# A change to a kernel

A Trainium2 kernel in Tile. Each change is traced through the code before it is run; then its result is given, and at the end why.

## The inputs

From the reference program:

~~~python
kernel_name = 'mk_gnn_ffn_d2_gnn_r16_6a7632'
~~~

The reference program's inputs, by name, type and shape:

~~~text
x: float32 [3125, 256]
src: int32 [50000]
dst: int32 [50000]
L0_gnn_W: float32 [256, 512]
L0_gnn_b: float32 [256]
L0_ffn_Wg: float32 [8, 256]
L0_ffn_bg: float32 [8]
L0_ffn_W1: float32 [8, 1024, 256]
L0_ffn_b1: float32 [8, 1024]
L0_ffn_W2: float32 [8, 256, 1024]
L0_ffn_b2: float32 [8, 256]
L1_gnn_W1: float32 [256, 256]
L1_gnn_W2: float32 [256, 256]
L1_gnn_b: float32 [256]
L1_ffn_router_w: float32 [8, 256]
L1_ffn_w1: float32 [8, 256, 256]
L1_ffn_b1: float32 [8, 256]
L1_ffn_w2: float32 [8, 256, 256]
L1_ffn_b2: float32 [8, 256]
~~~

## The kernel

This version passes the check below. Parts that the changes do not touch are left out, as marked.

~~~python
from contextlib import ExitStack
import concourse.bass as bass
import concourse.tile as tile
from concourse import mybir
from concourse.masks import make_identity
from concourse._compat import with_exitstack
F32 = mybir.dt.float32
F16 = mybir.dt.float16
BF16 = mybir.dt.bfloat16
I32 = mybir.dt.int32
AF = mybir.ActivationFunctionType
OP = mybir.AluOpType
AX = mybir.AxisListType
P = 128
D = 256
N = 3125
T = (N + P - 1) // P
LAST = N - (T - 1) * P
E = 50000
LA = 1
CD = (E + P - 1) // P
GE = 31
GP = GE + 1
NG = (CD + GE - 1) // GE
GC = 20
NK = (E + T * (P - 1)) // P
KC = 416
NE = 8
H = 1024
HC = H // P
# ... lines 31 to 49 stand in the diff
def groups(n, size, first=0):
    return [(a, min(a + size, n)) for a in range(first, n, size)]
def broadcast_rows(ap, n):
    return bass.AP(tensor=ap.tensor, offset=ap.offset, ap=[[0, P], [1, n]])
@with_exitstack
def gnn_ffn_kernel(ctx: ExitStack, tc: tile.TileContext, x, src_a, src_d, dst_d, dst_row,
# ... lines 56 to 58 left out
    PSUM = bass.MemoryType.PSUM
    const = ctx.enter_context(tc.tile_pool(name="const", bufs=1))
    keep = ctx.enter_context(tc.tile_pool(name="keep", bufs=1))
# ... lines 62 to 64 left out
    def bank(shape, dtype, tag, bufs=2):
        return psum.tile(shape, dtype, tag=tag, name=tag, bufs=bufs)
    X = keep.tile([P, T, D], F32)
# ... lines 68 to 74 left out
    nc.sync.dma_start(out=X[:LAST, T - 1, :], in_=x[(T - 1) * P:, :])
    ident = const.tile([P, P], F32)
    make_identity(nc, ident)
    eps = const.tile([P, 1], F32)
    nc.vector.memset(eps, EPS)
    iota_i = const.tile([P, KC], I32)
    nc.gpsimd.iota(iota_i, pattern=[[1, KC]], base=0, channel_multiplier=0)
    iota_f = const.tile([P, KC], F32)
    nc.vector.tensor_copy(iota_f, iota_i)
    iota_h = const.tile([P, KC], F16)
# ... lines 85 to 90 stand in the diff
                            pattern=[[1, NE], [-1, NE]], channel_multiplier=0)
    before = const.tile([P, NE, NE], BF16)
    nc.vector.tensor_copy(before, before_f)
    upper = const.tile([P, P], F32)
    nc.gpsimd.memset(upper, 1.0)
    nc.gpsimd.affine_select(out=upper, in_=upper, compare_op=OP.is_gt, fill=0.0, base=0,
                            pattern=[[1, P]], channel_multiplier=-1)
    upper_b = const.tile([P, P], BF16)
    nc.vector.tensor_copy(upper_b, upper)
    ones_f = const.tile([P, P], F32)
# ... lines 101 to 110 left out
    row2 = const.tile([P, 2], F32)
    nc.vector.tensor_copy(row2, rowi)
    real = const.tile([P, 1], F32)
# ... lines 114 to 123 left out
    fconst = of_first.enter_context(tc.tile_pool(name="fconst", bufs=1, side="right", reuse_waits="tile"))
# ... lines 125 to 145 left out
    with tc.tile_pool(name="edges", bufs=2) as ep:
# ... lines 147 to 156 left out
        qi = ep.tile([P, NG * GE], I32, bufs=1)
# ... lines 158 to 162 left out
        qb = ep.tile([P, NG, GP], BF16, bufs=1)
# ... lines 164 to 214 left out
        last = ep.tile([P, T], F32, bufs=1)
# ... lines 216 to 281 left out
    def top2(tp, n, score, score_exp, comb, best, sel):
        shape = [P, n, NE, NE]
        mine = score[:, :, :, None].to_broadcast(shape)
        other = score[:, :, None, :].to_broadcast(shape)
# ... lines 286 to 297 left out
        nc.vector.scalar_tensor_tensor(comb, rank, 1.5, score_exp, OP.is_lt, OP.mult)
# ... lines 299 to 301 left out
        nc.vector.tensor_reduce(total, comb, AX.X, OP.add)
        nc.vector.tensor_scalar(total, total, 1e-12, None, OP.max)
        nc.vector.reciprocal(total, total)
        nc.vector.tensor_mul(comb, comb, total[:, :, None].to_broadcast([P, n, NE]))
    class Routed:
# ... lines 307 to 312 stand in the diff
            pass
        return r
# ... lines 315 to 320 stand in the diff
        else:
            nc.vector.tensor_tensor(score, pl, bias[:, None, :].to_broadcast([P, n, NE]), OP.add)
        high = rp.tile([P, n], F32, name="high")
        nc.vector.tensor_reduce(high, score, AX.X, OP.max)
        ex = rp.tile([P, n, NE], F32, name="ex")
        nc.vector.tensor_tensor(ex, score, high[:, :, None].to_broadcast([P, n, NE]), OP.subtract)
        nc.scalar.activation(ex, ex, AF.Exp)
        comb = rp.tile([P, n, NE], F32, name="comb")
        best = rp.tile([P, n, NE], F32, name="best")
        sel = rp.tile([P, n, NE], F32, name="sel")
        if softmax_first:
            total = rp.tile([P, n], F32, name="total")
            nc.vector.tensor_reduce(total, ex, AX.X, OP.add)
            nc.vector.reciprocal(total, total)
            nc.vector.tensor_mul(ex, ex, total[:, :, None].to_broadcast([P, n, NE]))
            yield
            yield from top2(rp, n, ex, ex, comb, best, sel)
        else:
            yield
            yield from top2(rp, n, score, ex, comb, best, sel)
        if t1 == T:
            nc.vector.tensor_scalar(sel[:, n - 1, :], sel[:, n - 1, :], real, None, OP.mult)
# ... lines 343 to 350 stand in the diff
        yield
        yield
        count = rp.tile([P, NE * n], F32, name="count")
        nc.vector.tensor_copy(count, pp[:, 1].rearrange("p e t -> p (e t)"))
        upto = rp.tile([P, NE, n], F32, name="upto")
        flat = upto.rearrange("p e t -> p (e t)")
        nc.vector.tensor_tensor_scan(flat, ones_f[:, 0:1].to_broadcast([P, NE * n]), count, 0.0,
                                     OP.mult, OP.add)
        yield
        ends = upto[:, :, n - 1]
# ... lines 361 to 472 stand in the diff
        rows = ytab.shape[0]
        whole = rows // P
        zero = zeros[:, None, :].to_broadcast([P, whole, D])
        tc.keep_in_program_order(
            nc.sync.dma_start(out=ytab[:whole * P, :].rearrange("(p r) d -> p r d", p=P), in_=zero))
        if rows > whole * P:
            tc.keep_in_program_order(nc.sync.dma_start(out=ytab[whole * P:, :], in_=zeros[:rows - whole * P, :]))
    def score(sp, h, t0, t1, pl, Wt, xtab, also=None, kept=None, queue=nc.sync):
        first = HALVES[h][0]
        mv = norm_stats(lambda t: X[:, t, :], list(range(t0, t1)), "x")
# ... lines 483 to 487 left out
        for a, b in groups(t1 - t0, 2):
            pt = bank([P, 2, KD, P], F32, "tr")
# ... lines 490 to 494 left out
            for i in range(a, b):
                for k in range(KD):
                    nc.tensor.matmul(pl[:, t0 + i - first, :], hT[:, i - a, k, :], Wt[:, k, :],
                                     start=(k == 0), stop=(k == KD - 1))
        if kept is None:
            queue.dma_start(out=xtab[(t0 - first) * P:(t1 - first) * P, :].rearrange("(t p) d -> p t d", p=P),
                            in_=xn[:, :t1 - t0, :])
    def alone(dma, table, fresh=False):
        group = f"{table.name}{fresh}"
        tc.declare_no_dep(dma.ins, group=group, reason="other rows of the table")
# ... lines 505 to 617 stand in the diff
    def results(fp, h, r, ytab, t0, t1, over=False, bufs=2):
        first = HALVES[h][0]
        y2 = fp.tile([P, 2, 2, D], F32, name="y2", bufs=bufs)
        if not r.listed:
# ... lines 622 to 628 stand in the diff
        whole = min(t1, T - 1)
        if whole > t0:
            nc.sync.dma_start(out=y2[:, :whole - t0],
                              in_=ytab[2 * (t0 - first) * P:2 * (whole - first) * P, :]
                              .rearrange("(t p i) d -> p t i d", p=P, i=2))
        if t1 == T:
            nc.sync.dma_start(out=y2[:LAST, T - 1 - t0],
                              in_=ytab[2 * (T - 1 - first) * P:, :].rearrange("(p i) d -> p i d", i=2))
        return y2
# ... lines 638 to 643 left out
    def combine_all(fp, h, r, ytab, over, then=lambda t0, t1: None, bufs=2):
        for t0, t1 in groups(HALVES[h][1], 2, HALVES[h][0]):
            y2 = results(fp, h, r, ytab, t0, t1, over, bufs)
# ... lines 647 to 649 left out
    def store(t0, t1):
        whole = min(t1, T - 1)
# ... lines 652 to 660 left out
    qs = keep.tile([P, GW * P], BF16)
    cs = keep.tile([P, GW * P], BF16)
    def windows():
        with tc.tile_pool(name="windows", bufs=1, reuse_waits="tile") as wp:
# ... lines 665 to 706 left out
            of = wp.tile([P, GW, P], I32, name="w1")
# ... lines 708 to 711 left out
            low = wp.tile([P, GW, P], I32, name="w2")
# ... lines 713 to 730 left out
            for g0, g1 in groups(GW, 4):
                for dst, src in ((qs3, qf), (cs3, code)):
                    pt = bank([P, 4, P], F32, "tr")
# ... lines 734 to 737 left out
    def total_in(sp, into):
# ... lines 739 to 741 left out
        for _ in range(8):
            yield
        nc.vector.tensor_scalar(some_in, degin, 0.5, None, OP.is_gt)
        all_in = sp.tile([P, 1], F32, name="all_in")
        nc.vector.tensor_reduce(all_in, degin, AX.X, OP.add)
        yield
        yield
        pa = bank([1, 1], F32, "sb", 1)
        nc.tensor.matmul(pa, all_in, ones_f[:, 0:1], start=True, stop=True)
        yield
        nc.vector.tensor_scalar(missed, pa, -1.0, float(E), OP.mult, OP.add)
# ... lines 753 to 769 stand in the diff
            yield
        for i in range(2 * t0, 2 * t1):
            t = i // 2
            make(i + 1)
            hq, hc = hots.pop(i)
            if i % 2 == 0:
                at = hp.tile([P, T, P], BF16, name="at")
            g0 = i % 2 * n
# ... lines 778 to 784 stand in the diff
            if i % 2:
                nc.scalar.dma_start(out=atab[t], in_=at.rearrange("p i d -> p (i d)"))
    weights1 = (fW1, fb1, fW2, fb2)
    weights2 = (mw1, mb1, mw2, mb2)
    tabs1 = [tables(h, 1) for h in range(2)]
# ... lines 790 to 795 stand in the diff
                for t0, t1 in groups(b, 5, a):
                    first_layer(gp, t0, t1)
                    score(sp, h, t0, t1, pl[h], fWgt, tabs1[h][0])
                    if t0 < 10:
                        clear(tabs1[t0 // 5][1])
                if h == 0:
                    with tc.tile_pool(name="route", bufs=1, reuse_waits="tile") as rp:
                        routed1[0] = route(rp, 0, pl[0], fbgt, False, 1)
        def beside_first():
            yield from windows()
            with tc.tile_pool(name="route", bufs=1, reuse_waits="tile") as rp:
                yield from route_steps(routed1[1], rp, 1, pl[1], fbgt, False, 1)
# ... lines 808 to 814 stand in the diff
        kp = ctx.enter_context(tc.tile_pool(name="parts", bufs=1, side="right", reuse_waits="tile"))
        cp = ctx.enter_context(tc.tile_pool(name="comb1", bufs=2, side="right", reuse_waits="tile"))
        stats = kp.tile([P, T, 2], F32)
        parts = kp.tile([P, T, 3, D], BF16)
        def combine_and_split(h):
            for t0, t1 in groups(HALVES[h][1], 2, HALVES[h][0]):
                y2 = results(cp, h, routed1[h], tabs1[h][1], t0, t1)
                for _ in range(4):
# ... lines 823 to 839 left out
                    line = cp.tile([P, D], F32, name="line")
# ... lines 841 to 847 left out
                for t in range(t0, t1):
                    rest = cp.tile([P, D], F32, name="rest")
                    nc.vector.tensor_sub(rest, lines[t - t0], parts[:, t, 0, :])
                    nc.scalar.copy(parts[:, t, 1, :], rest)
                    rests.append(rest)
                yield
                yield
# ... lines 855 to 867 stand in the diff
        unfit_i = keep.tile([1, 1], I32)
        nc.vector.tensor_copy(unfit_i, unfit)
    def dense(gp, t, s, feat, some, emb, sq):
        both = gp.tile([P, 2, D], F32, name="both", bufs=2)
        nc.vector.scalar_tensor_tensor(both[:, 0, :], s, deg[:, t:t + 1], feat, OP.mult, OP.add)
        nc.vector.scalar_tensor_tensor(both[:, 1, :], s, deg[:, t:t + 1], feat, OP.mult, OP.mult)
        pt = bank([P, 2 * KD, P], F32, "tr")
        for k in range(2 * KD):
            nc.tensor.transpose(pt[:, k, :], both[:, k // KD, (k % KD) * P:(k % KD + 1) * P], ident)
        hT = gp.tile([P, 2 * KD, P], F32, name="hT4", bufs=2)
        nc.scalar.copy(hT, pt)
        po = bank([P, D], F32, "y")
        for k in range(2 * KD):
            nc.tensor.matmul(po, hT[:, k, :], (hW1t if k < KD else hW2t)[:, k % KD, :],
# ... lines 882 to 888 stand in the diff
        nc.scalar.activation(sq[:, :n], sq[:, :n], AF.Sqrt)
        nc.vector.tensor_scalar(sq[:, :n], sq[:, :n], 1e-12, None, OP.max)
        nc.vector.reciprocal(sq[:, :n], sq[:, :n])
        for t in range(t0, t1):
            nc.vector.scalar_tensor_tensor(X[:, t, :], emb[:, t - t0, :], sq[:, t - t0, :],
                                           X[:, t, :], OP.mult, OP.add)
    def plus_normed(t, xn):
        nc.gpsimd.tensor_add(X[:, t, :], X[:, t, :], xn)
    def to_the_end():
        tabs2 = [tables(h, 2, bool(h)) for h in range(2)]
        routed2 = [Routed(False), Routed()]
        with tc.tile_pool(name="ahead", bufs=6, side="right", reuse_waits="tile") as ap, \
                tc.tile_pool(name="prod", bufs=1, reuse_waits="tile") as gp:
            at = {}
            def load(t):
                if t % 8 < 6:
                    at[t] = ap.tile([P, T, P], BF16, name="at")
                else:
                    at[t] = gp.tile([P, T, P], BF16, name="at2", bufs=2)
                nc.sync.dma_start(out=at[t].rearrange("p i d -> p (i d)"), in_=atab[t])
# ... lines 909 to 915 left out
            def finish_tile(sp, t, s):
# ... lines 917 to 924 left out
                if t == t1 - 1:
# ... lines 926 to 931 left out
                    if h == 0 and t1 == HALVES[0][1]:
                        r = routed2[0]
                        with tc.tile_pool(name="route2", bufs=1, reuse_waits="tile") as rp:
# ... lines 935 to 945 left out
            with tc.tile_pool(name="score2", bufs=1, reuse_waits="tile") as sp:
                pairs = groups(T, 2)
                for n, batch in enumerate([pairs[:4]] + [[p] for p in pairs[4:]]):
# ... lines 949 to 961 left out
                    for (i0, i1), some in turns:
                        for i in range(i0, i1):
                            for a, b in some:
                                for t in range(a, b):
                                    for k in range(3):
                                        nc.tensor.matmul(sums[a][:, t - a, :], at[t][:, i, :],
# ... lines 968 to 970 left out
                        for t in range(a, b):
                            finish_tile(sp, t, sums[a][:, t - a, :])
        with tc.tile_pool(name="ffn2", bufs=3, side="right", reuse_waits="tile") as fp:
            def beside_third():
# ... lines 975 to 981 stand in the diff
                    for _ in range(3):
                        yield
                    for t in range(t0, t1):
# ... lines 985 to 1012 stand in the diff
            local = op.tile([P, KC], F32)
            dtile = op.tile([1, KC], I32)
            with tc.tile_pool(name="sort", bufs=1) as sp:
                def work(tag, dtype, n=CD):
                    return sp.tile([P, KC], dtype, tag=tag, name=tag)[:, :n]
                def sort_steps():
                    di = di_all
                    si = si_all
                    ti = work("i2", I32)
# ... lines 1022 to 1057 left out
                    ptile = bank([1, KC], F32, "tr")
# ... lines 1059 to 1117 left out
            with tc.tile_pool(name="gnn2", bufs=1) as gp:
# ... lines 1119 to 1124 left out
                        line = gp.tile([P, D + 1], F32, name="line", bufs=2)
# ... lines 1126 to 1132 left out
                for k0, k1 in groups(NK, GK):
                    _, at = nc.values_load_multi_w_load_instructions(
                        dtile[0:1, k0:k1], engines=[mybir.EngineType.DVE], min_val=0, max_val=T - 1,
                        skip_runtime_bounds_check_because="a count of tiles, held to T - 1")
                    for k in range(k0, k1):
                        g = gp.tile([P, D + 1], F32, bufs=12)
                        nc.gpsimd.indirect_dma_start(
                            out=g, out_offset=None, in_=table,
                            in_offset=bass.IndirectOffsetOnAxis(ap=idx[:, k:k + 1], axis=0))
# ... lines 1142 to 1147 left out
                for t0, t1 in groups(T, 5):
                    emb = gp.tile([P, 5, D], F32, name="emb", bufs=2)
                    sq = gp.tile([P, 5, 1], F32, name="sq", bufs=2)
                    some = gp.tile([P, 5, 1], F32, name="some", bufs=2)
                    nc.vector.tensor_scalar(some[:, :t1 - t0], acc[:, t0:t1, D:], 0.5, None, OP.is_gt)
                    for t in range(t0, t1):
                        i = t - t0
                        dense(gp, t, acc[:, t, :D], feat[:, t, :], some[:, i, :], emb[:, i, :], sq[:, i, :])
                    unit(emb, sq, t0, t1)
        tabs2 = [tables(h, 2) for h in range(2)]
        routed2 = []
        for h, (a, b) in enumerate(HALVES):
            with tc.tile_pool(name="score2", bufs=2, reuse_waits="tile") as sp, tc.tile_pool(name="route2", bufs=1, reuse_waits="tile") as rp:
                pl = bank([P, b - a, NE], F32, "sb", 1)
# ... lines 1162 to 1173 stand in the diff
    with fits_all.Else():
        to_the_end_by_edges()
def _layout(i):
    import numpy as np
    def lanes(a, n):
# ... lines 1179 to 1203 left out
def kernel(**inputs):
# ... lines 1205 to 1209 left out
    for name, a in _layout({k: np.asarray(v) for k, v in inputs.items()}).items():
        a = np.ascontiguousarray(a)
        arrays[f"in_{name}"] = a
        args.append(nc.dram_tensor(f"in_{name}", a.shape, mybir.dt.from_np(a.dtype), kind="ExternalInput").ap())
    args.append(nc.dram_tensor("out", [N, D], F32, kind="ExternalOutput").ap())
# ... lines 1215 to 1218 left out
~~~

## The check

Each version is built for the chip and then run in the instruction-level simulator with its race detector on. The run must end, and the outputs must be finite and agree with the reference within bounds. A version can fail by a data race, a semaphore race, a deadlock, NaN or inf, wrong values, a read of memory that it has not written, or a refusal by the build. The simulator fills memory that was never written with NaN and refuses most reads of bytes that still belong to an earlier tile. Tile gives a tile its slot at its first write; tiles of one tag take their slots in the order in which the code first writes them, while other ready work may be reordered; a deadlock over slots is found when the kernel is built.

## Change 1, to the kernel above

~~~diff
--- before.py
+++ after.py
@@ -31,19 +31,23 @@
 KD = D // P
 EPS = 1e-5
 assert NK <= KC
-S = 256
-SH = S // P
-HALVES = ((0, 13), (13, T))
-SETS = 16
-ALL = 20
-NL = ALL * SH
+HALVES = ((0, 14), (14, T))
+UNITS = (4, 3)
+FIXED = [NE * u for u in UNITS]
+SX = 2
+XS = 10
 def tokens(h):
     t0, t1 = HALVES[h]
     return min(t1 * P, N) - t0 * P
-assert all((2 * tokens(h) + NE * (S - 1)) // S <= ALL for h in range(2))
+def extra(h):
+    each = tokens(h) - UNITS[h] * P
+    return max(min(-(-each // (SX * P)) * m, (2 * tokens(h) - m * (UNITS[h] * P - SX * P + 1)) // (SX * P))
+               for m in range(1, NE + 1))
+assert max(extra(h) for h in range(2)) <= XS
 W = 4
 GT = P // W
 GW = (T * GT + P - 1) // P
+SG = GT // 2
 B = 32
 NB = (E - P) // B + 2
 BL = (E + B - 1) // B
@@ -85,6 +89,8 @@
     nc.vector.tensor_copy(iota_h, iota_i)
     iota_b = const.tile([P, P], BF16)
     nc.vector.tensor_copy(iota_b, iota_i[:, :P])
+    spread_g = const.tile([P, P, SG], BF16)
+    nc.vector.tensor_copy(spread_g, iota_i[:, :P, None].to_broadcast([P, P, SG]))
     before_f = const.tile([P, NE, NE], F32)
     nc.gpsimd.memset(before_f, 1.0)
     nc.gpsimd.affine_select(out=before_f, in_=before_f, compare_op=OP.is_gt, fill=0.0, base=0,
@@ -307,6 +313,11 @@
         def __init__(self, listed=True):
             self.listed = listed
             self.done = False
+            self.lists = {}
+        def column(self, c):
+            for (a, b), lists in self.lists.items():
+                if a <= c < b:
+                    return [x[:, c - a:c - a + 1] for x in lists]
     def route(*args, listed=True):
         r = Routed(listed)
         for _ in route_steps(r, *args):
@@ -315,6 +326,7 @@
     def route_steps(r, rp, h, pl, bias, softmax_first, layer):
         t0, t1 = HALVES[h]
         n = t1 - t0
+        room = float(UNITS[h] * P)
         score = rp.tile([P, n, NE], F32, name="score")
         if bias is None:
             nc.vector.tensor_copy(score, pl)
@@ -343,8 +355,8 @@
             nc.vector.tensor_scalar(best[:, n - 1, :], best[:, n - 1, :], real, None, OP.mult)
         selb = rp.tile([P, NE, n], BF16, name="selb")
         nc.vector.tensor_copy(selb, sel.rearrange("p t e -> p e t"))
-        for _ in range(3):
-            yield
+        yield
+        yield
         pp = bank([P, 2, NE, n], F32, "sa", 1)
         nc.tensor.matmul(pp[:, 0], upper_b, selb, start=True, stop=True)
         nc.tensor.matmul(pp[:, 1], all_b, selb, start=True, stop=True)
@@ -361,112 +373,131 @@
         many = rp.tile([P, NE], F32, name="many")
         nc.vector.tensor_copy(many[:, 0:1], ends[:, 0:1])
         nc.vector.tensor_sub(many[:, 1:], ends[:, 1:], ends[:, :NE - 1])
-        yield
-        manyi = rp.tile([P, NE], I32, name="manyi")
-        nc.vector.tensor_scalar(manyi, many, float(S - 1), None, OP.add)
-        nc.vector.tensor_scalar(manyi, manyi, S.bit_length() - 1, None, OP.arith_shift_right)
-        sets = rp.tile([P, NE], F32, name="sets")
-        nc.vector.tensor_copy(sets, manyi)
-        yield
-        last = rp.tile([P, NE], F32, name="last")
-        nc.vector.tensor_tensor_scan(last, ones_f[:, :NE], sets, 0.0, OP.mult, OP.add)
-        r.over = keep.tile([1, 1], F32, tag=f"over{layer}{h}", name="over")
-        nc.vector.tensor_scalar(r.over, last[0:1, NE - 1:], -float(SETS), 0.0, OP.add, OP.max)
-        yield
         shift = rp.tile([P, NE], F32, name="shift")
-        nc.vector.tensor_sub(shift, last, sets)
-        nc.vector.tensor_scalar(shift, shift, float(S), None, OP.mult)
+        nc.vector.tensor_scalar(shift, iota_f[:, :NE], room, None, OP.mult)
+        stop = rp.tile([P, NE], F32, name="stop")
+        nc.vector.tensor_scalar(stop, shift, room - 0.5, None, OP.add)
         nc.vector.tensor_sub(shift[:, 1:], shift[:, 1:], ends[:, :NE - 1])
         yield
+        extrai = rp.tile([P, NE], I32, name="extrai")
+        nc.vector.tensor_scalar(extrai, many, -room, 0.0, OP.add, OP.max)
+        nc.vector.tensor_scalar(extrai, extrai, SX * P - 1, None, OP.add)
+        nc.vector.tensor_scalar(extrai, extrai, (SX * P).bit_length() - 1, None, OP.arith_shift_right)
+        extras = rp.tile([P, NE], F32, name="extras")
+        nc.vector.tensor_copy(extras, extrai)
+        r.last = keep.tile([P, NE], F32, tag=f"last{layer}{h}", name="last")
+        nc.vector.tensor_tensor_scan(r.last, ones_f[:, :NE], extras, 0.0, OP.mult, OP.add)
+        r.over = r.last[0:1, NE - 1:]
+        yield
+        away = rp.tile([P, NE], F32, name="away")
+        nc.vector.tensor_sub(away, r.last, extras)
+        nc.vector.tensor_scalar(away, away, float(SX * P), FIXED[h] * P - 0.5, OP.mult, OP.add)
+        nc.vector.tensor_sub(away, away, stop)
         place = rp.tile([P, NE, n], F32, name="place")
         nc.vector.tensor_sub(place.rearrange("p e t -> p (e t)"), flat, count)
         nc.vector.tensor_add(place, place, pp[:, 0])
+        yield
         nc.vector.tensor_add(place, place, shift[:, :, None].to_broadcast([P, NE, n]))
-        yield
-        past = rp.tile([1, ALL, NE], F32, name="past")
-        nc.vector.tensor_tensor(past, iota_f[0:1, :ALL, None].to_broadcast([1, ALL, NE]),
-                                last[0:1, None, :].to_broadcast([1, ALL, NE]), OP.is_ge)
-        who = rp.tile([1, ALL], F32, name="who")
-        nc.vector.tensor_reduce(who, past, AX.X, OP.add)
-        r.expert = keep.tile([1, ALL], I32, tag=f"expert{layer}{h}", name="expert")
-        nc.vector.tensor_scalar(r.expert, who, float(NE - 1), None, OP.min)
-        yield
+        past = rp.tile([P, NE, n], F32, name="past")
+        nc.vector.tensor_tensor(past, place, stop[:, :, None].to_broadcast([P, NE, n]), OP.is_gt)
+        nc.vector.tensor_mul(past, past, away[:, :, None].to_broadcast([P, NE, n]))
+        nc.vector.tensor_add(place, place, past)
         one = [best, rp.tile([P, n, NE], F32, name="second")]
         nc.vector.tensor_sub(one[1], sel, best)
-        at = rp.tile([P, 2, n], F32, name="at")
-        r.weight = keep.tile([P, 2, n], F32, tag=f"weight{layer}{h}", name="weight")
+        r.at = keep.tile([P, 2, n], F32, tag=f"at{layer}{h}", name="at")
         for i in range(2):
             yield
             got = rp.tile([P, n, NE], F32, name="got")
             nc.vector.tensor_mul(got, one[i], place.rearrange("p e t -> p t e"))
-            nc.vector.tensor_reduce(at[:, i, :], got, AX.X, OP.add)
-            got = rp.tile([P, n, NE], F32, name="got")
-            nc.vector.tensor_mul(got, one[i], comb)
-            nc.vector.tensor_reduce(r.weight[:, i, :], got, AX.X, OP.add)
-        yield
-        r.weight_x = keep.tile([P, 2, n], F32, tag=f"weightx{layer}{h}", name="weight_x")
-        nc.vector.scalar_tensor_tensor(r.weight_x, at, float(SETS * S) - 0.5, r.weight, OP.is_gt, OP.mult)
+            nc.vector.tensor_reduce(r.at[:, i, :], got, AX.X, OP.add)
+        yield
+        def weights():
+            r.weight = keep.tile([P, 2, n], F32, tag=f"weight{layer}{h}", name="weight")
+            for i in range(2):
+                got = rp.tile([P, n, NE], F32, name="got")
+                nc.vector.tensor_mul(got, one[i], comb)
+                nc.vector.tensor_reduce(r.weight[:, i, :], got, AX.X, OP.add)
+                yield
+            r.weight_x = keep.tile([P, 2, n], F32, tag=f"weightx{layer}{h}", name="weight_x")
+            nc.vector.scalar_tensor_tensor(r.weight_x, r.at, FIXED[h] * P - 0.5, r.weight, OP.is_gt, OP.mult)
         if not r.listed:
-            nc.vector.tensor_sub(r.weight, r.weight, r.weight_x)
             assert t1 < T
             r.place = keep.tile([P, 2, n], I32, tag=f"place{layer}{h}", name="place")
             r.place_y = keep.tile([P, 2, n], I32, tag=f"placey{layer}{h}", name="place_y")
-            nc.vector.tensor_copy(r.place, at)
-            nc.vector.tensor_scalar(r.place_y, at, float(SETS * S - 1), None, OP.min)
+            nc.vector.tensor_copy(r.place, r.at)
+            nc.vector.tensor_scalar(r.place_y, r.at, float(FIXED[h] * P - 1), None, OP.min)
+            yield from weights()
+            nc.vector.tensor_sub(r.weight, r.weight, r.weight_x)
             r.done = True
             return
         if t1 == T:
-            away = rp.tile([P, 1], F32, name="away")
-            nc.vector.tensor_scalar(away, real, -float(NL * P), float(NL * P), OP.mult, OP.add)
-            nc.vector.tensor_scalar(at[:, :, n - 1], at[:, :, n - 1], away, None, OP.add)
+            none = rp.tile([P, 1], F32, name="none")
+            nc.vector.tensor_scalar(none, real, -float(1 << 15), float(1 << 15), OP.mult, OP.add)
+            nc.vector.tensor_scalar(r.at[:, :, n - 1], r.at[:, :, n - 1], none, None, OP.add)
+        yield from list_steps(r, rp, h, layer, 0, FIXED[h])
+        yield from weights()
+        r.done = True
+        yield
+    def list_steps(r, rp, h, layer, c0, c1):
+        t0, t1 = HALVES[h]
+        n = t1 - t0
+        nl = c1 - c0
         ati = rp.tile([P, 2, n], I32, name="ati")
-        nc.vector.tensor_copy(ati, at)
+        nc.vector.tensor_copy(ati, r.at)
         qi = rp.tile([P, 2, n], I32, name="qi")
         nc.vector.tensor_scalar(qi, ati, P - 1, None, OP.bitwise_and)
         qb = rp.tile([P, 2, n], BF16, name="qb")
         nc.vector.tensor_copy(qb, qi)
         nc.vector.tensor_scalar(qi, ati, 7, None, OP.arith_shift_right)
         cb = rp.tile([P, 2, n], BF16, name="cb")
-        nc.vector.tensor_copy(cb, qi)
+        nc.vector.tensor_scalar(cb, qi, -float(c0), None, OP.add)
         cols = []
         for i in range(2):
             yield
-            lane = rp.tile([P, n, P], BF16, name=f"lane{i}")
-            for a, b in groups(n, 7):
-                nc.vector.tensor_tensor(lane[:, a:b], qb[:, i, a:b, None].to_broadcast([P, b - a, P]),
-                                        iota_b[:, None, :].to_broadcast([P, b - a, P]), OP.is_equal)
-                yield
-            col = rp.tile([P, n, 2, NL], BF16, name=f"col{i}")
-            nc.vector.tensor_tensor(col[:, :, 1, :], cb[:, i, :, None].to_broadcast([P, n, NL]),
-                                    iota_b[:, None, :NL].to_broadcast([P, n, NL]), OP.is_equal)
-            nc.vector.tensor_tensor(col[:, :, 0, :], col[:, :, 1, :],
-                                    iota_b[:, 1:n + 1, None].to_broadcast([P, n, NL]), OP.mult)
-            nc.vector.tensor_scalar(col[:, :, 1, :], col[:, :, 1, :], row2[:, i:i + 1], None, OP.mult)
+            lane = rp.tile([P, P, n], BF16, name=f"lane{i}")
+            nc.vector.tensor_tensor(lane, qb[:, i, None, :].to_broadcast([P, P, n]), spread_g[:, :, :n], OP.is_equal)
+            yield
+            col = rp.tile([P, 2, nl, n], BF16, name=f"col{i}")
+            nc.vector.tensor_tensor(col[:, 1], cb[:, i, None, :].to_broadcast([P, nl, n]), spread_g[:, :nl, :n],
+                                    OP.is_equal)
+            nc.vector.tensor_tensor(col[:, 0], col[:, 1],
+                                    iota_b[:, None, 1:n + 1].to_broadcast([P, nl, n]), OP.mult)
+            nc.vector.tensor_scalar(col[:, 1], col[:, 1], row2[:, i:i + 1], None, OP.mult)
             cols.append((lane, col))
-        for _ in range(3):
-            yield
-        pt = bank([P, 2, NL], F32, "sa", 1)
+        for _ in range(2):
+            yield
+        pt = bank([P, 2, nl], F32, "sa", 1)
         for i, (lane, col) in enumerate(cols):
             for t in range(n):
-                nc.tensor.matmul(pt, lane[:, t, :], col[:, t], start=(i + t == 0), stop=(i + t == n))
-            yield
-        yield
-        low = rp.tile([P, NL], F32, name="low")
+                nc.tensor.matmul(pt, lane[:, :, t], col[:, :, :, t], start=(i + t == 0), stop=(i + t == n))
+            yield
+        yield
+        low = rp.tile([P, nl], F32, name="low")
         nc.vector.tensor_scalar(low, pt[:, 1, :], -float(2 * P), None, OP.add)
-        which = rp.tile([P, NL], F32, name="which")
+        which = rp.tile([P, nl], F32, name="which")
         nc.vector.scalar_tensor_tensor(which, pt[:, 0, :], float(2 * P), low, OP.mult, OP.add)
-        r.put = keep.tile([P, NL], I32, tag=f"put{layer}{h}", name="put")
-        r.take = keep.tile([P, NL], I32, tag=f"take{layer}{h}", name="take")
-        whole = rp.tile([P, NL], I32, name="whole")
+        put = keep.tile([P, nl], I32, tag=f"put{layer}{h}{c0}", name="put")
+        take = keep.tile([P, nl], I32, tag=f"take{layer}{h}{c0}", name="take")
+        whole = rp.tile([P, nl], I32, name="whole")
         nc.vector.tensor_scalar(whole, which, 0.0, None, OP.max)
-        nc.vector.tensor_scalar(r.take, whole, 1, None, OP.arith_shift_right)
-        none = rp.tile([P, NL], F32, name="none")
+        nc.vector.tensor_scalar(take, whole, 1, None, OP.arith_shift_right)
+        none = rp.tile([P, nl], F32, name="no")
         nc.vector.tensor_scalar(none, pt[:, 0, :], 0.5, float(1 << 20), OP.is_lt, OP.mult)
-        nc.vector.tensor_tensor(r.put, which, none, OP.max)
-        r.done = True
-        yield
+        nc.vector.tensor_tensor(put, which, none, OP.max)
+        r.lists[c0, c1] = (take, put)
+    def extra_sets(rp, h, r, layer):
+        past = rp.tile([1, XS, NE], F32, name="xpast")
+        nc.vector.tensor_tensor(past, iota_f[0:1, :XS, None].to_broadcast([1, XS, NE]),
+                                r.last[0:1, None, :].to_broadcast([1, XS, NE]), OP.is_ge)
+        who = rp.tile([1, XS], F32, name="who")
+        nc.vector.tensor_reduce(who, past, AX.X, OP.add)
+        r.expert = keep.tile([1, XS], I32, tag=f"expert{layer}{h}", name="expert")
+        nc.vector.tensor_scalar(r.expert, who, float(NE - 1), None, OP.min)
+        if r.listed:
+            for _ in list_steps(r, rp, h, layer, FIXED[h], FIXED[h] + XS * SX):
+                pass
     def tables(h, layer, listed=True):
-        rows = ((HALVES[h][1] - HALVES[h][0]) * P, 2 * tokens(h)) if listed else (ALL * S, ALL * S)
+        rows = ((HALVES[h][1] - HALVES[h][0]) * P, 2 * tokens(h)) if listed else ((FIXED[h] + XS * SX) * P,) * 2
         return (dram.tile([rows[0], D], F32, name=f"xtab{layer}{h}{int(listed)}"),
                 dram.tile([rows[1], D], F32, name=f"ytab{layer}{h}{int(listed)}"))
     def clear(ytab):
@@ -505,113 +536,139 @@
         tc.add_to_no_dep_group(group, dma.ins)
     ENGINES = {mybir.EngineType.PE, mybir.EngineType.DVE, mybir.EngineType.Activation,
                mybir.EngineType.Pool, mybir.EngineType.SP}
-    def experts(fp, sets, routed, tabs, weights, nh, act, ahead, beside=(), fresh=False, early=0):
+    def fixed(h):
+        return [(h, e, None) for e in range(NE)]
+    def extras_of(h):
+        return [(h, None, x) for x in range(XS)]
+    def load_weights(fp, weights, nh, e, got, part):
         W1, b1, W2, b2 = weights
+        if part == 0:
+            w1 = fp.tile([P, KD, nh * P], F32, name="w1")
+            nc.sync.dma_start(out=w1, in_=W1[e].rearrange("e (k p) h -> p (e k) h", p=P))
+            bt = fp.tile([P, 1, nh], F32, name="bt", bufs=3)
+            nc.sync.dma_start(out=bt, in_=b1[:, e, :])
+            got += [w1, bt]
+        else:
+            w2 = fp.tile([P, nh, D], F32, name="w2")
+            nc.sync.dma_start(out=w2, in_=W2[e].rearrange("e (c p) d -> p (e c) d", p=P))
+            b2t = fp.tile([P, D], F32, name="b2t", bufs=3)
+            nc.sync.dma_start(out=b2t, in_=b2[e, :].to_broadcast([P, D]))
+            got += [w2, b2t]
+    def experts(fp, sets, routed, tabs, weights, nh, act, beside=(), fresh=False, early=0, loaded=None,
+                now=None, room=8):
         lead = 2 if nh > 2 else 3
         beside = list(beside)
-        who, loaded, taken, turned = {}, {}, {}, {}
+        loaded = {} if loaded is None else loaded
+        who, turned = {}, {}
+        taken = {}
+        at = [0, 0]
+        todo = []
+        for k, (h, e, x) in enumerate(sets):
+            first, n = (UNITS[h] * e, UNITS[h]) if x is None else (FIXED[h] + SX * x, SX)
+            todo += [(k, first + j, j, n) for j in range(n)]
+        def units(k):
+            h, e, x = sets[k]
+            return (UNITS[h] * e, UNITS[h]) if x is None else (FIXED[h] + SX * x, SX)
         def slot():
             for b in beside:
                 next(b, None)
         def expert(k):
-            h, s = sets[k]
-            if (h, s) not in who:
-                mine = [i for g, i in sets if g == h]
+            h, e, x = sets[k]
+            if x is None:
+                return slice(e, e + 1)
+            if (h, x) not in who:
+                mine = [i for g, _, i in sets if g == h and i is not None]
                 _, regs = nc.values_load_multi_w_load_instructions(
                     routed[h].expert[0:1, mine[0]:mine[-1] + 1], engines=[mybir.EngineType.SP],
                     min_val=0, max_val=NE - 1,
                     skip_runtime_bounds_check_because="a count of experts, held to NE - 1")
                 who.update({(h, i): v for i, v in zip(mine, regs)})
-            return bass.ds(who[h, s], 1)
-        def load1(k):
-            if k < len(sets):
-                e = expert(k)
-                w1 = fp.tile([P, KD, nh * P], F32, name="w1")
-                nc.sync.dma_start(out=w1, in_=W1[e].rearrange("e (k p) h -> p (e k) h", p=P))
-                bt = fp.tile([P, 1, nh], F32, name="bt", bufs=3)
-                nc.sync.dma_start(out=bt, in_=b1[:, e, :])
-                loaded[k] = [w1, bt]
-        def load2(k):
-            if k < len(sets):
-                e = expert(k)
-                w2 = fp.tile([P, nh, D], F32, name="w2")
-                nc.sync.dma_start(out=w2, in_=W2[e].rearrange("e (c p) d -> p (e c) d", p=P))
-                b2t = fp.tile([P, D], F32, name="b2t", bufs=3)
-                nc.sync.dma_start(out=b2t, in_=b2[e, :].to_broadcast([P, D]))
-                loaded[k] += [w2, b2t]
-        def take(upto, most):
-            while len(taken) < len(sets) and most:
-                k = len(taken)
-                if k >= (upto if routed[sets[k][0]].listed else upto - ahead + 3):
-                    return
-                h, s = sets[k]
+            return bass.ds(who[h, x], 1)
+        def load(k, part):
+            if k < len(sets) and len(loaded.setdefault(k, [])) == 2 * part:
+                load_weights(fp, weights, nh, expert(k), loaded[k], part)
+        def take(most):
+            while most and at[0] < len(todo):
+                k, c, j, n = todo[at[0]]
+                h = sets[k][0]
                 if not routed[h].done:
                     return
                 if not routed[h].listed:
-                    g = fp.tile([P, SH, D], F32, name="rows", bufs=4)
-                    nc.sync.dma_start(out=g, in_=tabs[h][0][s * S:(s + 1) * S, :].rearrange("(j p) d -> p j d", p=P))
-                    taken[k] = [g[:, j, :] for j in range(SH)]
-                    most -= 1
+                    if k >= len(turned) + 3:
+                        return
+                    g = fp.tile([P, max(UNITS), D], F32, name="rows", bufs=4)
+                    nc.sync.dma_start(out=g[:, :n], in_=tabs[h][0][c * P:(c + n) * P, :].rearrange("(j p) d -> p j d", p=P))
+                    taken[k] = [g[:, i, :] for i in range(n)]
+                    at[0] += n
                     continue
-                taken[k] = []
-                for j in range(SH):
-                    c = s * SH + j
-                    g = fp.tile([P, D], F32, name="g", bufs=SH * ahead)
-                    nc.gpsimd.indirect_dma_start(
-                        out=g, out_offset=None, in_=tabs[h][0],
-                        in_offset=bass.IndirectOffsetOnAxis(ap=routed[h].take[:, c:c + 1], axis=0))
-                    taken[k].append(g)
+                if at[0] >= at[1] + room:
+                    return
+                g = fp.tile([P, D], F32, name="g", bufs=room)
+                nc.gpsimd.indirect_dma_start(
+                    out=g, out_offset=None, in_=tabs[h][0],
+                    in_offset=bass.IndirectOffsetOnAxis(ap=routed[h].column(c)[0], axis=0))
+                taken.setdefault(k, []).append(g)
+                at[0] += 1
                 most -= 1
         def turn(k):
             if k < len(sets):
-                px = bank([P, KD, S], F32, "tr")
-                for j in range(SH):
-                    for i in range(KD):
-                        nc.tensor.transpose(px[:, i, j * P:(j + 1) * P], taken[k][j][:, i * P:(i + 1) * P], ident)
-                turned[k] = fp.tile([P, KD, S], F32, name="xs", bufs=2)
-                nc.vector.tensor_copy(turned[k], px)
+                n = units(k)[1]
+                turned[k] = fp.tile([P, KD, max(UNITS) * P], F32, name="xs", bufs=1)
+                for i in range(KD):
+                    px = bank([P, max(UNITS), P], F32, "tr")
+                    for j in range(n):
+                        nc.tensor.transpose(px[:, j, :], taken[k][j][:, i * P:(i + 1) * P], ident)
+                    nc.vector.tensor_copy(turned[k][:, i, :n * P], px[:, :n].rearrange("p j l -> p (j l)"))
+                at[1] += n
         with tc.manual_schedule(engines=ENGINES):
             for _ in range(early):
                 slot()
-            take(1 + ahead, 1)
+            take(units(0)[1])
             for k in range(lead):
-                load1(k)
-                load2(k)
-            take(1 + ahead, ahead)
+                load(k, 0)
+                load(k, 1)
+            take(room)
             turn(0)
-            for k, (h, s) in enumerate(sets):
+            for k, (h, e, x) in enumerate(sets):
+                if now is not None:
+                    now[0] = k
+                c0, n = units(k)
                 w1, bt, w2, b2t = loaded[k]
-                hid = fp.tile([P, nh, S], F32, name="hid", bufs=2)
+                hid = fp.tile([P, nh, max(UNITS) * P], F32, name="hid", bufs=2 if nh == 2 else 1)
                 for c in range(nh):
-                    ph = bank([P, 2, S], F32, "big")
+                    ph = bank([P, max(UNITS) * P], F32, "big")
                     for i in range(KD):
-                        nc.tensor.matmul(ph[:, 0, :], w1[:, i, c * P:(c + 1) * P], turned[k][:, i, :],
+                        nc.tensor.matmul(ph[:, :n * P], w1[:, i, c * P:(c + 1) * P], turned[k][:, i, :n * P],
                                          start=(i == 0), stop=(i == KD - 1))
-                    nc.scalar.activation(hid[:, c, :], ph[:, 0, :], act, bias=bt[:, 0, c:c + 1])
+                        if i == 0 or nh == 2:
+                            slot()
+                    nc.scalar.activation(hid[:, c, :n * P], ph[:, :n * P], act, bias=bt[:, 0, c:c + 1])
                     slot()
-                load1(k + lead)
+                load(k + lead, 0)
                 turn(k + 1)
-                take(k + 2 + ahead, 3)
+                take(1)
                 slot()
-                ys = fp.tile([P, SH, D], F32, name="ys", bufs=3)
-                for j in range(SH):
+                if not routed[h].listed:
+                    ys = fp.tile([P, max(UNITS), D], F32, name="ys", bufs=2)
+                for j in range(n):
                     py = bank([P, D], F32, "y")
                     for c in range(nh):
                         nc.tensor.matmul(py, hid[:, c, j * P:(j + 1) * P], w2[:, c, :],
                                          start=(c == 0), stop=(c == nh - 1))
-                        if c == nh // 2 and nh > 2:
+                        if c % 2 and c < nh - 1:
                             slot()
-                    nc.vector.tensor_add(ys[:, j, :], py, b2t)
+                    y = fp.tile([P, D], F32, name="y", bufs=4) if routed[h].listed else ys[:, j, :]
+                    nc.vector.tensor_add(y, py, b2t)
                     if routed[h].listed:
-                        c = s * SH + j
                         alone(nc.gpsimd.indirect_dma_start(
-                            out=tabs[h][1], out_offset=bass.IndirectOffsetOnAxis(ap=routed[h].put[:, c:c + 1], axis=0),
-                            in_=ys[:, j, :], in_offset=None, bounds_check=2 * tokens(h) - 1, oob_is_err=False),
+                            out=tabs[h][1], out_offset=bass.IndirectOffsetOnAxis(ap=routed[h].column(c0 + j)[1], axis=0),
+                            in_=y, in_offset=None, bounds_check=2 * tokens(h) - 1, oob_is_err=False),
                             tabs[h][1], fresh)
+                    take(1)
                     slot()
-                load2(k + lead)
+                load(k + lead, 1)
                 if not routed[h].listed:
-                    nc.sync.dma_start(out=tabs[h][1][s * S:(s + 1) * S, :].rearrange("(j p) d -> p j d", p=P), in_=ys)
+                    nc.sync.dma_start(out=tabs[h][1][c0 * P:(c0 + n) * P, :].rearrange("(j p) d -> p j d", p=P), in_=ys[:, :n])
             for b in beside:
                 for _ in b:
                     pass
@@ -622,7 +679,7 @@
             for t in range(t0, t1):
                 for i in range(2):
                     nc.gpsimd.indirect_dma_start(
-                        out=y2[:, t - t0, i, :], out_offset=None, in_=ytab if over else ytab[:SETS * S, :],
+                        out=y2[:, t - t0, i, :], out_offset=None, in_=ytab if over else ytab[:FIXED[h] * P, :],
                         in_offset=bass.IndirectOffsetOnAxis(
                             ap=(r.place if over else r.place_y)[:, i, t - first:t - first + 1], axis=0))
             return y2
@@ -753,17 +810,15 @@
         yield
     def count_edges(hp, t0, t1):
         C = W * T
-        n = GT // 2
+        n = SG
         hots = {}
         def make(i):
             if i < 2 * t1:
                 mine = slice(i * n, (i + 1) * n)
-                hq = hp.tile([P, n, P], BF16, name="hq")
-                nc.vector.tensor_tensor(hq, qs[:, mine, None].to_broadcast([P, n, P]),
-                                        iota_b[:, None, :].to_broadcast([P, n, P]), OP.is_equal)
-                hc = hp.tile([P, n, C], BF16, name="hc")
-                nc.vector.tensor_tensor(hc, cs[:, mine, None].to_broadcast([P, n, C]),
-                                        iota_b[:, None, :C].to_broadcast([P, n, C]), OP.is_equal)
+                hq = hp.tile([P, P, n], BF16, name="hq")
+                nc.vector.tensor_tensor(hq, qs[:, None, mine].to_broadcast([P, P, n]), spread_g, OP.is_equal)
+                hc = hp.tile([P, C, n], BF16, name="hc")
+                nc.vector.tensor_tensor(hc, cs[:, None, mine].to_broadcast([P, C, n]), spread_g[:, :C, :], OP.is_equal)
                 hots[i] = hq, hc
         make(2 * t0)
         for _ in range(4):
@@ -778,7 +833,7 @@
             for g in range(0, n, 4):
                 pa = bank([P, 4, T, W], F32, "sb" if g % 8 else "sa", 1)
                 for j in range(4):
-                    nc.tensor.matmul(pa[:, j], hq[:, g + j, :], hc[:, g + j, :], start=True, stop=True)
+                    nc.tensor.matmul(pa[:, j], hq[:, :, g + j], hc[:, :, g + j], start=True, stop=True)
                 nc.scalar.copy(at[:, :, W * (g0 + g):W * (g0 + g + 4)].rearrange("p i (g w) -> p i g w", w=W),
                                pa.rearrange("p g i w -> p i g w"))
                 yield
@@ -790,6 +845,10 @@
     routed1 = [None, Routed()]
     into = keep.tile([P, GW, W], F32)
     with tc.tile_pool(name="ffn", bufs=2, reuse_waits="tile") as fp:
+        loaded1 = {k: [] for k in range(2)}
+        for k in range(2):
+            for part in range(2):
+                load_weights(fp, weights1, HC, slice(k, k + 1), loaded1[k], part)
         with tc.tile_pool(name="gnn", bufs=2, reuse_waits="tile") as gp, tc.tile_pool(name="score", bufs=2, reuse_waits="tile") as sp:
             pl = [bank([P, b - a, NE], F32, ("sa", "sb")[h], 1) for h, (a, b) in enumerate(HALVES)]
             for h, (a, b) in enumerate(HALVES):
@@ -808,7 +867,7 @@
             with tc.tile_pool(name="onehots", bufs=2, reuse_waits="tile") as hp:
                 yield from total_in(hp, into)
                 yield from count_edges(hp, 0, T)
-            for _ in range((SETS + 1) * 13 - steps[0]):
+            while now[0] <= NE:
                 yield
             yield from combine_and_split(0)
         of_first.close()
@@ -855,13 +914,9 @@
                 for t in range(t0, t1):
                     nc.gpsimd.tensor_sub(parts[:, t, 2, :], rests[t - t0], parts[:, t, 1, :])
                 yield
-        steps = [0]
-        def counted(work):
-            for _ in work:
-                steps[0] += 1
-                yield
-        experts(fp, [(h, s) for h in range(2) for s in range(SETS)], routed1, tabs1, weights1, HC, AF.Relu, 4,
-                [counted(beside_first())])
+        now = [0]
+        experts(fp, fixed(0) + fixed(1), routed1, tabs1, weights1, HC, AF.Relu, [beside_first()],
+                loaded=loaded1, now=now)
         unfit = keep.tile([1, 1], F32)
         nc.vector.tensor_add(unfit, routed1[0].over, routed1[1].over)
         nc.vector.tensor_add(unfit, unfit, missed)
@@ -882,7 +937,7 @@
                              start=(k == 0), stop=(k == 2 * KD - 1))
         nc.vector.scalar_tensor_tensor(emb, po, some, hbt, OP.mult, OP.add)
         nc.vector.scalar_tensor_tensor(emb, emb, 0.01, emb, OP.mult, OP.max)
-        junk = gp.tile([P, D], F32, name="junk", bufs=2)
+        junk = gp.tile([P, D], F32, name="junk", bufs=1)
         nc.scalar.activation(junk, emb, AF.Square, accum_out=sq)
     def unit(emb, sq, t0, t1):
         n = t1 - t0
@@ -975,7 +1030,7 @@
                 with tc.tile_pool(name="route3", bufs=1, reuse_waits="tile") as rp:
                     yield from route_steps(routed2[1], rp, 1, state["pl"], None, True, 2)
             def beside_fourth():
-                for _ in range((SETS + 1) * 5 + 3):
+                while now2[0] <= NE:
                     yield
                 for t0, t1 in groups(HALVES[0][1], 2):
                     y2 = results(cp, 0, routed2[0], tabs2[0][1], t0, t1)
@@ -985,28 +1040,31 @@
                         combine(0, routed2[0].weight, y2, t0, t)
                         yield
                     store(t0, t1)
-            experts(fp, [(h, s) for h in range(2) for s in range(SETS)], routed2, tabs2, weights2, KD, AF.Gelu,
-                    8, [beside_third(), beside_fourth()], early=3)
+            now2 = [0]
+            experts(fp, fixed(0) + fixed(1), routed2, tabs2, weights2, KD, AF.Gelu,
+                    [beside_third(), beside_fourth()], early=3, now=now2, room=12)
             with tc.tile_pool(name="last", bufs=1, reuse_waits="tile") as lp:
                 combine_all(lp, 1, routed2[1], tabs2[1][1], False, store, 6)
             over = small.tile([1, 1], F32, name="over2")
             nc.vector.tensor_add(over, routed2[0].over, routed2[1].over)
             over_i = small.tile([1, 1], I32, name="over_i")
             nc.vector.tensor_copy(over_i, over)
-        more = nc.values_load(over_i[0:1, 0:1], min_val=0, max_val=2 * (ALL - SETS),
-                              skip_runtime_bounds_check_because="sets over SETS, of two halves")
+        more = nc.values_load(over_i[0:1, 0:1], min_val=0, max_val=2 * XS,
+                              skip_runtime_bounds_check_because="extra sets of two halves")
         with tc.If(more > 0):
             with tc.tile_pool(name="ffn2", bufs=3, reuse_waits="tile") as fp:
                 for h in range(2):
-                    experts(fp, [(h, s) for s in range(SETS, ALL)], routed2, tabs2, weights2, KD, AF.Gelu, 4,
-                            fresh=True)
+                    with tc.tile_pool(name="route4", bufs=1, reuse_waits="tile") as rp:
+                        extra_sets(rp, h, routed2[h], 2)
+                    experts(fp, extras_of(h), routed2, tabs2, weights2, KD, AF.Gelu, fresh=True)
                     combine_all(fp, h, routed2[h], tabs2[h][1], True, store)
     def to_the_end_by_edges():
         with tc.tile_pool(name="ffn", bufs=2, reuse_waits="tile") as fp:
             combine_all(cp, 1, routed1[1], tabs1[1][1], False)
             for h in range(2):
-                experts(fp, [(h, s) for s in range(SETS, ALL)], routed1, tabs1, weights1, HC, AF.Relu, 4,
-                        fresh=True)
+                with tc.tile_pool(name="route4", bufs=1, reuse_waits="tile") as rp:
+                    extra_sets(rp, h, routed1[h], 1)
+                experts(fp, extras_of(h), routed1, tabs1, weights1, HC, AF.Relu, fresh=True)
                 combine_all(cp, h, routed1[h], tabs1[h][1], True)
         with tc.tile_pool(name="sorted", bufs=1) as op:
             idx = op.tile([P, KC], I32)
@@ -1162,12 +1220,13 @@
                 for t0, t1 in groups(b, 5, a):
                     score(sp, h, t0, t1, pl, rWt, tabs2[h][0], plus_normed)
                 routed2.append(route(rp, h, pl, None, True, 2))
+                extra_sets(rp, h, routed2[h], 2)
         with tc.tile_pool(name="ffn2", bufs=3, reuse_waits="tile") as fp:
             for h in range(2):
                 clear(tabs2[h][1])
-                experts(fp, [(h, s) for s in range(ALL)], routed2, tabs2, weights2, KD, AF.Gelu, 4)
+                experts(fp, fixed(h) + extras_of(h), routed2, tabs2, weights2, KD, AF.Gelu)
                 combine_all(cp, h, routed2[h], tabs2[h][1], False, store)
-    other = nc.values_load(unfit_i[0:1, 0:1], min_val=0, max_val=E + 2 * (ALL - SETS),
+    other = nc.values_load(unfit_i[0:1, 0:1], min_val=0, max_val=E + 2 * XS,
                            skip_runtime_bounds_check_because="edges and sets that do not fit")
     with tc.If(other == 0) as fits_all:
         to_the_end()
~~~

### Trace

1. Hunks in order.
- Constants: HALVES (0,14),(14,25); UNITS (4,3); FIXED [32,24]; SX=2, XS=10; SG=16.
- `spread_g`: new const tile, [P,128,16] BF16, 4096 bytes per partition.
- `Routed.lists` and `column`.
- `route_steps`: fixed room per expert, `r.last`, `r.at`, nested `weights()`.
- `list_steps`: `lane`/`col` with tile index innermost, bank "sa", put/take tags with c0.
- `extra_sets`, `tables`, `fixed`, `extras_of`, `load_weights`.
- `experts`: sets of 4, 3 or 2 units; tags g, rows, xs (bufs 1), hid, ys, y; banks "tr", "big", "y".
- `count_edges`: one-hots transposed in layout.
- Preloaded weights, `now` gates, `junk` bufs 1, callers and load bounds.

2. Does the build-time assertion hold? tokens(0)=1792, tokens(1)=3125-1792=1333. For h=0, each=1280, ceil(1280/256)=5. m=1: min(5,12)=5; m=2: min(10,(3584-514)//256=11)=10; m=3: min(15,(3584-771)//256=10)=10; m=4: 9. For h=1, each=949, giving 4 per expert; m=2: min(8,9)=8; m=3: (2666-387)//256=8. The maximum is 10, equal to XS, so it holds.

3. Is the placement arithmetic right? `shift` starts as e*room, `stop` is taken as e*room+room-0.5 before `shift[:, 1:]` loses `ends`. A token with index q in expert e gets place q+e*room. If q>=room, `away` adds (last-extras)*256+FIXED*128-0.5-stop, which yields q-room+base+FIXED*128. With room 512, e=2, q=515 and base 0: 1539 becomes 4099, column 32, lane 3. `extrai` is (max(many-room,0)+255)>>8, and `(SX * P).bit_length() - 1` is 8. The places are integers below 2^24, exact on the fp32 path the Trainium skill describes.

4. Do list columns resolve? `cb` is (at>>7)-c0: for c0=0, overflow gives 32 to 51, outside nl=32, so no match. Absent tokens sit at 32768, column 256; less 24 is 232, beyond nl=20. `spread_g[:, :nl, :n]` fits since nl<=32 and n<=14<16. The matmul takes `lane[:, :, t]` as 128 columns with step n and `col[:, :, :, t]` as 2 by nl, against pt [P,2,nl]: equal counts, at most 256 bytes, one bank. start is i+t==0, stop is i=1,t=n-1. `column(c)` finds (0,32) or (32,52), (0,24) or (24,44). The `put` and `take` tags of one half's two lists have distinct c0 suffixes.

5. Do the new PSUM shapes fit? px [P,4,P] F32 is 2048 bytes; ph [P,512] is 2048; pp is 2*8*14*4=896; pa is unchanged at 1600. Each is within a bank. `if i == 0 or nh == 2: slot()` lets other matmuls run while ph is open. The Trainium skill confines the damage of a first matmul to its own bank and quadrants, and live tiles have separate banks, so ph keeps its partial sum.

6. Does the one-slot `xs` get overwritten early? All ph matmuls of set k read `turned[k]` before `turn(k + 1)` is issued. `hid` with one slot at nh=8 is written in set k+1 only after the py matmuls of set k. w1 of set k+2 replaces w1 of set k after its last ph; w2 likewise through `load(k + lead, 1)`. These waits all point backwards in program order.

7. Can a gather run past its slots, or `turn` find too few rows? First phase, room 8: `take(4)` gives at[0]=4, `take(room)` stops at 8, `turn(0)` sets at[1]=4. Set 0: turn(1) makes at[1]=8, then 1+4 takes reach 13. Set 1: turn(2) needs 12, has 13; then 18. Middle: 23, 28, then 32 at the half boundary. g has 8 slots and at[0] stays below at[1]+8 before each take, so the reused tile is already turned.

8. Is routed1[1] done by `turn(8)` at k=7? Slots per set at nh=8: 16+1+4*(3+1)=33. Sets 0 to 5 give 198 slots, and three takes are needed in set 6. The old kernel gave 13 per set and had to be done before the row at set 15, with about 190 slots at the last usable take. The new count is larger and `route_steps` has fewer yields. The yields of `windows` are left out.

9. The same in the second phase: `early=3`, and 6+1+4=11 slots per set at nh=2. The third take from the end of set 6 comes at 3+66+6+1+1=77 slots. The old kernel's last take before its turn(16) came at 3+14*5+2=75. The tail after pp drops by about five yields, and half 1 has 11 tiles instead of 12. So the deadline is no tighter. For the unlisted half, `k >= len(turned) + 3` keeps three sets ahead in four `rows` slots.

10. Does the gate `while now[0] <= NE` loop for ever? After the last set now[0] is 15, so the drain passes it. It opens at k=9, after all scatters or stores of half 0 (k=0 to 7) were issued, and Tile orders the table reads after them. `now` and `now2` are bound before the generators are advanced.

11. Are preloaded weights fetched twice? `loaded1[k]` holds four entries, so `len(...) == 2 * part` is false for both parts. The tag names and shapes are those of the later loads, and `slice(e, e + 1)` keeps the axis that `"e (k p) h -> p (e k) h"` needs.

12. Could two "tr" tiles per `turn` deadlock against a beside generator that holds a "tr" tile across a yield? px of i=0 is released by its copy before px of i=1 is written, so one free slot suffices if slots come from a free pool. Lines 734-737 are left out; this remains a small risk.

13. `count_edges`: `hq[:, :, g + j]` is 128 columns with step 16, and hc 100 columns; operands, both in SBUF, start at partition 0. Reading `spread_g[:, :C, :]` is covered by the const write.

14. Space: ffn changes by 8 KiB of hid halves that cancel, g equal, y 4 against ys 6 KiB. ffn2 grows: hid +4, ys and y +6, rows +8, g -4, about +14 KiB, and const +4 KiB. The total cannot be formed from the printed lines, so a refusal for space is possible but not shown.

15. Unlisted gaps: xtab rows without a token are read as before in whole blocks; the lines that prepare that table are left out. With `(FIXED[h] + XS * SX) * P`=6656 rows, `place` tops out at column 51, inside. Overflowed tokens read `place_y` and get weight minus `weight_x`, zero.

16. Weighing: no printed line breaks. The riskiest access is the reuse of the single `xs` slot, closed by all ph matmuls preceding `turn(k + 1)`. Remaining doubts are SBUF space in ffn2 and the unseen yields around "tr". The forecast is a pass.

Verdict before the run: it passes the check (chance of passing: 73 in 100).

### Result

The version passed the check. It also gave the right result on a Trainium2 chip.

## Why change 1 passed

A near version deadlocked:

~~~text
DeadlockException: Deadlock detected!
Tile rows_10403 (needed by I-10404, InstDMACopy from kernel.py::600) is waiting for a slot of tag 'rows' (without tag= or offset=, a tile's tag is its name) of pool 'ffn2' (bufs=4); all of that tag's slots are held by rows_10395, rows_10397, rows_10399, rows_10401.
Tile g_11097 (needed by I-11100, InstDMACopy from kernel.py::607) is waiting for a slot of tag 'g' (without tag= or offset=, a tile's tag is its name) of pool 'ffn2' (bufs=8); all of that tag's slots are held by g_10989, g_10993, g_11042, g_11046, g_11050, g_11054, g_11058, g_11062.
[cut]
~~~

From that version to this one:

~~~diff
--- before.py
+++ after.py
@@ -595,5 +595,5 @@
                     return
                 if not routed[h].listed:
-                    if at[0] + n > at[1] + 3 * max(UNITS):
+                    if k >= len(turned) + 3:
                         return
                     g = fp.tile([P, max(UNITS), D], F32, name="rows", bufs=4)
~~~

The place easiest to break is the row prefetch in `take`: for an unlisted half it does not decrement `most`, so only its guard bounds how many `rows` tiles (`bufs=4`) are written before `turn` reads any.

With `k >= len(turned) + 3`, the first `take` loads sets 0, 1 and 2, returns at set 3, and never leaves more than three unturned sets, whatever `n` is.

The near guard counted units: `at[0] + n > at[1] + 3 * max(UNITS)`, limit 12. For fixed sets of half 0, `n` is 4, so both guards admit three sets. In `extras_of(h)`, `n` is `SX` = 2, so it admits six (2k + 2 <= 12), while every tile still takes a whole slot. The sixth waits for a slot that only a later `turn` frees: `turn(1)`, which stands behind set 0's matmuls, whose `w1` load SP issues after this DMA. The message shows this: one `rows` tile waiting, four held, in pool `ffn2`. The near run was refused at build.

The `g` tile with `bufs=8` belongs to a `room=8` call, so not to the main `ffn2` call with `room=12`; that it waits as a consequence is likely, not named. The deciding rule, that once all of a tag's slots are held one must be released before a further tile of the tag is written, comes from the code and the message.

The trace in hindsight. Step 9 decided it by naming the guard and the four `rows` slots, but it did not run the `n` = 2 extra sets where the near version stuck, and step 16 ranked `xs` riskiest instead.

One false count, step 9: "The tail after pp drops by about five yields". After `pp` the steps that differ go from 21 yields to 17, four fewer; the fifth removed yield stands before `pp`. The deadline argument survives.

The pass settles the space doubt of step 14 and the "tr" doubt of step 12. Steps 8, 12 and 15 leaned partly on left-out lines.

To carry over. When a prefetch guard is set against a tag's `bufs`, count tiles rather than the units inside them, and run it for every caller, including the one with the smallest sets.
